# A change to a kernel

A Trainium2 kernel in raw Bass. Each change is traced through the code before it is run; then its result is given, and at the end why.

## The inputs

From the reference program:

~~~python
kernel_name = 'mk_recurrent_d1_jaxref_r8_d7aa6b'
~~~

The reference program's inputs, by name, type and shape:

~~~text
L0_attn_x: float32 [16, 512, 128]
L0_attn_conv_w: float32 [128, 1, 4]
L0_attn_conv_b: float32 [128]
L0_attn_W_r: float32 [128, 128]
L0_attn_b_r: float32 [128]
L0_attn_W_i: float32 [128, 128]
L0_attn_b_i: float32 [128]
L0_attn_log_a: float32 [128]
L0_attn_W_out: float32 [128, 128]
L0_attn_gamma: float32 [128]
L0_ffn_wqkv: float32 [2, 128, 1536]
L0_ffn_q_scale: float32 [2, 64]
L0_ffn_k_scale: float32 [2, 64]
L0_ffn_wo: float32 [2, 512, 128]
L0_ffn_ln_g: float32 [2, 128]
L0_ffn_ln_b: float32 [2, 128]
L0_ffn_w1: float32 [2, 128, 682]
L0_ffn_b1: float32 [2, 682]
L0_ffn_w2: float32 [2, 341, 128]
L0_ffn_b2: float32 [2, 128]
~~~

## The kernel

This version passes the check below. Parts that the changes do not touch are left out, as marked.

~~~python
from contextlib import ExitStack
import numpy as np
import concourse.bass as bass
from concourse import mybir
F32 = mybir.dt.float32
BF16 = mybir.dt.bfloat16
F32R = mybir.dt.float32r
ALU = mybir.AluOpType
ACT = mybir.ActivationFunctionType
AX = mybir.AxisListType.X
NB, L, D = 16, 512, 128
TPB = L // 128
NT = NB * TPB
DEPTH, HEADS, DH, WIN = 2, 8, 64, 64
INNER = HEADS * DH
# ... lines 16 to 23 left out
def program(nc, d, out):
    ctx = ExitStack()
    with ctx:
        def sb(name, shape, dt=F32):
            return ctx.enter_context(nc.sbuf_tensor(name, shape, dt))
        def sem(name):
            return ctx.enter_context(nc.semaphore(name))
        X = sb("X", [128, NB * L])
        A = sb("A", [128, NB * L])
        B = sb("B", [128, NB * L])
        wqkv = sb("wqkv", [128, 2, 3 * INNER], F32R)
        wo = sb("wo", [128, DEPTH, 4, 128])
        w1r = sb("w1r", [128, 2, 2 * HID], F32R)
        w2r = sb("w2r", [128, 2, 3, 128], F32R)
        wr = sb("wr", [128, 3, 128])
        tabl = sb("tabl", [128, 2, TPB, 2, DH])
        cols = sb("cols", [128, 32])
        gam = sb("gam", [128, 128])
        idf = sb("idf", [128, 128])
        idb = sb("idb", [128, 128], BF16)
        mask = sb("mask", [128, 4, 64], BF16)
# ... lines 45 to 51 stand in the diff
        b1g = sb("b1g", [128, 2, 3])
        ss = sb("ss", [128, 16])
        sums = sb("sums", [128, 16, 2])
        rr = sb("rr", [128, 16])
        nm = sb("nm", [128, 8])
        den = sb("den", [128, 8])
        rden = sb("rden", [128, 8])
        oT = sb("oT", [128, 4, L])
        norm = sb("norm", [128, 3 * L])
        h2, sq, rsd = (norm[:, j * L:(j + 1) * L] for j in range(3))
        hsh = sb("hsh", [128, 2, L])
        side = sb("side", [128, 3, L])
        hT = sb("hT", [128, 2, 2, L], F32R)
# ... lines 65 to 67 left out
        with ExitStack() as phase:
            t1, t2, t3, sqk = (sp_(n_, [128, 1024]) for n_ in ("t1", "t2", "t3", "sqk"))
            P, PT = (sp_(n_, [128, 8, 128]) for n_ in ("P", "PT"))
            qT = sp_("qT", [128, 4, 128])
            kT = sp_("kT", [128, 4, 5, 64])
            Vn, Vs = (sp_(n_, [128, TPB, INNER]) for n_ in ("Vn", "Vs"))
# ... lines 74 to 79 left out
        CB, BR, BI, LA = (cols[:, i:i + 1] for i in range(4))
        cw = [cols[:, 4 + j:5 + j] for j in range(4)]
        one, eps_ln, eps_rms, ln2x8, mln2, part = (cst[:, i:i + 1] for i in range(6))
        avg = part.to_broadcast([128, 128])
        ax, ez, u, dd, lnu, ru, half, nx, mx = (ab[:, i:i + 1] for i in range(9))
        hbr, hbi = ab[:, 9:10], ab[:, 10:11]
        tq = [t1, t3]
        xr = [side[:, 0, :], side[:, 1, :]]
        xnb = side[:, 2, :]
        wk = [side[:, 0, :], side[:, 1, :]]
        wraw = B[:, 0:3 * INNER]
        qs0, qs1 = B[:, 2048:2304], oT[:, 2, 0:256]
# ... lines 92 to 104 left out
        def tiles(buf):
            return buf.rearrange("p (t d) -> p t d", t=TPB)
        def heads(buf):
            return buf.rearrange("p (h e) -> p h e", e=DH)
        def hit(i, first):
            b, r = divmod(i - first, 4)
            return b if r == 0 and 0 <= b < NB else None
# ... lines 112 to 118 stand in the diff
            k = (2 * t + w) % 5
            return slice(k, k + 2) if k < 4 else slice(0, 5, 4)
        def masks(t, w):
            if t == 0 and w == 0:
                return slice(0, 2)
# ... lines 124 to 131 stand in the diff
        s_out = [sem("s_out0"), sem("s_out1")]
        s_qkv, s_vm, s_sim, s_tpq, s_tpk, s_tpp, s_av = (
            sem(n_) for n_ in ("s_qkv", "s_vm", "s_sim", "s_tpq", "s_tpk", "s_tpp", "s_av"))
        s_wo, s_mu, s_va, s_tx, s_mmo, s_ug, s_ua, s_y, s_gr, s_gi, s_te, s_b1 = (
            sem(n_) for n_ in ("s_wo", "s_mu", "s_va", "s_tx", "s_mmo", "s_ug", "s_ua", "s_y", "s_gr", "s_gi", "s_te", "s_b1"))
        s_sq, s_rr0, s_rr, s_PT, s_v, s_qk, s_o, s_e = (
            sem(n_) for n_ in ("s_sq", "s_rr0", "s_rr", "s_PT", "s_v", "s_qk", "s_o", "s_e"))
        s_x, s_sqh, s_rv, s_rs, s_ln0, s_ln, s_ez, s_lnu, s_whi, s_hnhi, s_gl, s_r, s_ti, s_w2hi, s_hxhi, s_cv0, s_h0hi = (
            sem(n_) for n_ in ("s_x", "s_sqh", "s_rv", "s_rs", "s_ln0", "s_ln", "s_ez", "s_lnu", "s_whi",
# ... lines 141 to 148 stand in the diff
            sem(n_) for n_ in ("s_hxf", "s_xf", "s_cv", "s_xi", "s_a2n", "s_hs", "s_osum", "s_eg", "s_em", "s_eo"))
        s_zero, s_nmr, s_nrm, s_add, s_tn, s_pn, s_hi, s_h, s_hnlo, s_a2, s_in, s_hxlo, s_wlo1, s_tabm1 = (
            sem(n_) for n_ in ("s_zero", "s_nmr", "s_nrm", "s_add", "s_tn", "s_pn", "s_hi", "s_h", "s_hnlo", "s_a2", "s_in", "s_hxlo", "s_wlo1", "s_tabm1"))
        def tensor(e):
            def mm(o, lhsT, rhs, start=True, stop=True):
                return e.matmul(o, lhsT, rhs, start=start, stop=stop, skip_group_check=True)
            def ln_turn(b, bank):
                e.wait_ge(s_nrm, b + 1)
                for t in range(TPB):
                    k = e.transpose(ps[:, bank, t * 128:(t + 1) * 128], xnb[:, t * 128:(t + 1) * 128], idf[:])
                k.then_inc(s_tx, 1)
# ... lines 160 to 163 left out
            def qk_proj(l, i):
                b, t = divmod(i, TPB)
                n = l * NT + i
                if n == 0:
                    e.wait_ge(s_wlo, 2)
                elif i == 0:
                    e.wait_ge(s_wlo1, 2)
                if n == 0:
                    e.wait_ge(s_h0, 2)
                elif t == 0:
                    e.wait_ge(s_h, l * NB + b)
                if n:
                    e.wait_ge(s_t2, n)
                product(ps[:, 0, :], b, t, 0)
                product(ps[:, 1, :], b, t, 1).then_inc(s_qkv, 1)
            def v_proj(l, i):
                n = l * NT + i
                b, t = divmod(i, TPB)
                if n == 0:
                    e.wait_ge(s_wlo, 3)
                elif i == 0:
                    e.wait_ge(s_wlo1, 3)
                if i >= 4:
                    e.wait_ge(s_o, n - 3)
                elif i:
                    e.wait_ge(s_v, n)
                product(ps[:, 7, :], b, t, 2).then_inc(s_vm, 1)
# ... lines 191 to 203 left out
            def turn_p(l, i):
                n = l * NT + i
                e.wait_ge(s_qk, min(n + 2, l * NT + NT))
                e.wait_ge(s_kt, min(n + 2, l * NT + NT))
# ... lines 208 to 224 left out
            def sims(l, i):
                n, t = l * NT + i, i % TPB
                e.wait_ge(s_qk, n + 1)
                e.wait_ge(s_kt, n + 1)
                if n == 0:
                    e.wait_ge(s_mask, 48)
                if n:
                    e.wait_ge(s_e, 2 * n)
                for hh, (p, _) in enumerate(HALF):
                    for w in range(2):
                        mm(ps[64 * w:64 * w + 64, 3 + hh, :].rearrange("p (c k) -> p c k", c=4), idb[p, p],
                           mask[p, masks(t, w), :].rearrange("p s k -> p (s k)").unsqueeze(1).to_broadcast([64, 4, 128]), True, False)
                for c in range(4):
                    for hh, (p, _) in enumerate(HALF):
                        for w in range(2):
                            k = mm(ps[64 * w:64 * w + 64, 3 + hh, c * 128:(c + 1) * 128].rearrange("p (s k) -> p s k", s=2),
                                   qT[p, c, 64 * w:64 * w + 64], kT[p, c, windows(t, w), :], False, True)
                        if c == 3:
                            k.then_inc(s_sim, 1)
# ... lines 244 to 269 left out
            def mean(l, b, bank):
                e.wait_ge(s_h2, 32 * (l * NB + b + 1))
# ... lines 272 to 275 left out
            def bias1(l):
                e.wait_ge(s_w1, 16 * (l + 1))
                if l:
                    e.wait_ge(s_hxf, 3 * NB)
                else:
                    e.wait_ge(s_x, 2)
# ... lines 282 to 304 left out
            def up_in(l, b, j):
# ... lines 306 to 308 left out
                elif j == 0:
                    e.wait_ge(s_wlo, 4 + l)
                    e.wait_ge(s_hnlo, m + 1)
                    e.wait_ge(s_t2, (l + 1) * NT)
# ... lines 313 to 320 left out
            def down(l, b):
                m = l * NB + b
                if b == 0:
                    e.wait_ge(s_w2lo, l + 1)
# ... lines 325 to 330 left out
                for j, (o, n) in enumerate(CH):
                    if m < 2 * NB - 1:
                        e.wait_ge(s_hxlo, 3 * m + j + 1)
                    elif j < 2:
                        e.wait_ge(s_hxlo1, j + 1)
# ... lines 336 to 339 left out
            def gates(b):
# ... lines 341 to 343 left out
                elif b == 2:
                    e.wait_ge(s_hc, NB)
                elif b == 3:
# ... lines 347 to 353 left out
            def end_turn(b):
# ... lines 355 to 357 left out
                elif b < NB - 3:
# ... lines 359 to 362 left out
                for t in range(TPB):
                    k = e.transpose(ps[:, end_bank(b), t * 128:(t + 1) * 128], x[:, t * 128:(t + 1) * 128], idf[:])
                k.then_inc(s_te, 1)
            def spin(n):
                for _ in range(n):
                    mm(ps[:, 4, :], zero[:, 0:128], zero)
            zero = P[:, 0:2, :].rearrange("p g k -> p (g k)").bitcast(BF16)
            e.wait_ge(s_zero, 1)
            spin(16)
            e.wait_ge(s_idf, 16)
# ... lines 373 to 379 stand in the diff
                for i in range(NT + 4):
                    if i == 3:
# ... lines 382 to 387 stand in the diff
                        rec_out(b, 2)
# ... lines 389 to 395 stand in the diff
                        extra = True
                    if 0 <= i - 4 < NT:
                        attend(l, i - 4)
                    if 0 < i - 2 < NT:
                        sims(l, i - 2)
# ... lines 401 to 410 left out
                    if i >= 5:
                        if not extra:
                            side_free(l, i - 1)
                        elif l == 0:
                            if i > 7:
                                e.wait_ge(s_x, hit(i, -4) + 1)
                        elif hit(i, 10) is not None:
                            e.wait_ge(s_osq, hit(i, 6) + 1)
                    if (b := hit(i, 5)) is not None:
                        e.wait_ge(s_o, l * NT + 4 * b + 2)
                        if l == 0 and b == 0:
                            e.wait_ge(s_wts, 32)
                            e.wait_ge(s_x, 2)
                        proj(l, b, 0, 2)
                    if (b := hit(i, 7)) is not None:
                        e.wait_ge(s_o, l * NT + 4 * b + 4)
                        if l == 0 and b == 0:
                            e.wait_ge(s_x, 3)
                        proj(l, b, 1, 2)
                    if (b := hit(i, 8)) is not None:
# ... lines 431 to 439 stand in the diff
                            e.wait_ge(s_xf, NB)
                            e.wait_ge(s_gl, 3 * NB)
                            e.wait_ge(s_hxf, 3 * NB)
# ... lines 443 to 453 stand in the diff
                    if l == 0 and b < NB:
                        gates(b)
# ... lines 456 to 477 left out
                        end_turn(b - 2)
        def scalar(e):
# ... lines 480 to 486 stand in the diff
                e.wait_ge(s_tx, b + 1)
# ... lines 488 to 493 stand in the diff
                w = wk[b % 2]
                e.wait_ge(s_a2n, b + 1)
                act(w, w, ACT.Ln, scale=-1.0, bias=one).then_inc(s_rt0, 1)
                e.wait_ge(s_rt0, b + 1)
                act(w, w, ACT.Exp, scale=0.5, bias=mln2).then_inc(s_rt, 1)
            def rec_square(b, bank):
# ... lines 500 to 502 left out
                act(xnb, ps[:, bank, :], ACT.Square).then_inc(s_osq, 1)
            def rec_rms():
                e.wait_ge(s_osum, NB)
                act(ro[:], ro[:], ACT.Ln, scale=1.0 / D, bias=eps_rms).then_inc(s_rms0, 1)
                e.wait_ge(s_rms0, 1)
                act(ro[:], ro[:], ACT.Exp, scale=-0.5).then_inc(s_rms, 1)
            def rec_scale(b):
                e.wait_ge(s_rms, 1)
                e.wait_ge(s_oa, b + 1)
                for t in range(TPB):
                    a = A[:, b * L + t * 128:b * L + (t + 1) * 128]
                    k = act(a, a, ACT.Copy, scale=ro[:, b, t:t + 1])
                k.then_inc(s_s, 1)
            def log_var(l, b, bank):
                m = l * NB + b
                e.wait_ge(s_va, m + 1)
                act(rsd[:], ps[:, bank, :], ACT.Ln, bias=eps_ln).then_inc(s_rv, 1)
            def root_var(l, b):
                m = l * NB + b
                e.wait_ge(s_rv, m + 1)
                act(rsd[:], rsd[:], ACT.Exp, scale=-0.5).then_inc(s_rs, 1)
# ... lines 524 to 529 left out
            def square(l, i):
                n = l * NT + i
                e.wait_ge(s_qkv, n + 1)
                if n:
                    e.wait_ge(s_ss, n)
                act(heads(sqk[:]), ps[:, 0:2, :].rearrange("p i (h e) -> p (i h) e", e=DH), ACT.Square).then_inc(s_sq, 1)
            def norm_rt(l, i):
                n = l * NT + i
                e.wait_ge(s_ss, n + 1)
                if n:
                    e.wait_ge(s_tn, n)
                act(rr[:], ss[:], ACT.Ln, scale=65536.0).then_inc(s_rr0, 1)
                e.wait_ge(s_rr0, n + 1)
                act(rr[:], rr[:], ACT.Exp, scale=-0.5, bias=ln2x8).then_inc(s_rr, 1)
# ... lines 544 to 549 left out
            def exps(l, i, s):
# ... lines 551 to 553 left out
                if n:
                    e.wait_ge(s_rd, 2 * n - 1 + s)
                e.wait_ge(s_nm, 2 * n + s + 1)
                for g in range(4 * s, 4 * s + 4):
                    k = act(P[:, g, :], ps[:, 3 + s, (g % 4) * 128:(g % 4 + 1) * 128], ACT.Exp,
                            bias=nm[:, g:g + 1], accum_out=den[:, g:g + 1])
# ... lines 560 to 571 left out
            def keep_q(l, i):
                n = l * NT + i
                e.wait_ge(s_tpq, n + 1)
                if n:
                    e.wait_ge(s_sim, 2 * n)
                act(qT[:], ps[:, 5, :].rearrange("p (c q) -> p c q", c=4), ACT.Copy).then_inc(s_qk, 1)
# ... lines 578 to 592 left out
            def gelu(l, b, j):
# ... lines 594 to 599 left out
                act(gl[j][0:n, :], ps[0:n, 3 + j, :], ACT.Gelu, bias=b1g[0:n, 1, j:j + 1]).then_inc(s_gl, 1)
            def split_hx(l, b, j):
# ... lines 602 to 605 left out
                elif b > 1:
                    e.wait_ge(s_y, m - 1)
                act(hxr[0:n, b % 2, 0, j, :], hxf[0:n, j, :], ACT.Copy).then_inc(s_hxhi, 1)
            def conv(b):
                if b == 1:
                    e.wait_ge(s_wo, 2 * NB)
                elif b:
                    e.wait_ge(s_xi, b - 1)
                act(cv[b % 2], seq(A, b), ACT.Identity, scale=cw[3], bias=CB).then_inc(s_cv0, 1)
# ... lines 615 to 620 stand in the diff
                if b > 1:
                    e.wait_ge(s_xi, b - 1)
                act(ti[b % 2], ps[:, 7, :], ACT.Tanh, scale=0.5, bias=hbi).then_inc(s_ti, 1)
            def end_turn(b):
# ... lines 625 to 627 left out
                act(ge[b % 2], ps[:, end_bank(b), :], ACT.Tanh, scale=0.5).then_inc(s_th, 1)
            def first_shift():
                act(hT[64:128, 0, :, 0:1], hsh[64:128, :, 0:1], ACT.Copy).then_inc(s_h0hi, 1)
                e.wait_ge(s_tx, 1)
                act(hT[0:64, 0, 0, :], ps[0:64, 2, :], ACT.Copy).then_inc(s_h0hi, 1)
                act(hT[64:128, 0, 0, 1:L], ps[64:128, 2, 0:L - 1], ACT.Copy).then_inc(s_h0hi, 1)
            e.preload_act_table_set(ATTN)
            e.wait_ge(s_cst, 1)
            ln_root(0)
# ... lines 637 to 646 stand in the diff
                for i in range(NT + 4):
                    if 0 <= i - 1 < NT:
                        keep_v(l, i - 1)
                    if 0 <= i - 3 < NT:
# ... lines 651 to 659 stand in the diff
                    if 0 <= i - 4 < NT:
                        keep_o(l, i - 4)
                    if 1 < i - 1 < NT:
                        norm_rt(l, i - 1)
                    if i == 0:
                        norm_rt(l, 0)
                        if l:
                            square(l, 1)
# ... lines 668 to 678 stand in the diff
                            rec_decay(b)
                        if (b := hit(i, 12)) is not None:
                            root_var(l, b)
                        for b in due(i, 1, {0: 4, 1: 6}):
                            rec_root2(b)
                        if (b := hit(i, 9)) is not None:
                            square_hc(l, b)
# ... lines 686 to 694 stand in the diff
                        if l == 0:
                            e.wait_ge(s_mask, 48)
                        act(w1r[:, 0, :], w1, ACT.Copy, scale=lcol(l, 0)).then_inc(s_whi, 1)
                    if i == 6:
                        e.wait_ge(s_w2, 16 * (l + 1))
# ... lines 700 to 705 left out
                    if i == NT + 2:
                        e.wait_ge(s_ss0, (l + 1) * NT)
# ... lines 708 to 710 left out
                    if 0 <= i - 2 < NT:
                        exps(l, i - 2, 0)
# ... lines 713 to 722 stand in the diff
                    root_var(l, NB - 2)
                    rec_rms()
                for b in range(NB + 3):
# ... lines 726 to 743 left out
                    if l == 0 and 3 <= b < 6:
                        c = b - 3
                        e.wait_ge(s_wq1, 16 * (c + 1))
# ... lines 747 to 770 left out
        def vector(e):
            def ts(o, a, s1, s2, op0, op1):
                return e.tensor_scalar(o, a, s1, s2, op0, op1)
            def ts1(o, a, s1, op0):
                return e.tensor_scalar(o, a, s1, None, op0)
            def set_decay(part):
                if part == 0:
                    e.wait_ge(s_mask, 48)
                    ts1(nx, LA, -1.0, ALU.mult).then_inc(s_dk, 1)
                    e.wait_ge(s_dk, 1)
                    ts1(mx, nx, 0.0, ALU.max)
                    e.tensor_tensor(ax, LA, nx, ALU.max).then_inc(s_dcy, 1)
                if part == 1:
                    e.wait_ge(s_ez, 1)
                    ts1(u, ez, 1.0, ALU.add).then_inc(s_dcy, 1)
                    e.wait_ge(s_dcy, 2)
                    e.reciprocal(ru, u)
                    ts1(dd, u, -1.0, ALU.add).then_inc(s_dk, 1)
                    e.wait_ge(s_dk, 2)
                    e.tensor_tensor(dd, ez, dd, ALU.subtract).then_inc(s_dk, 1)
                if part == 2:
                    e.wait_ge(s_lnu, 1)
                    e.wait_ge(s_dk, 3)
                    e.scalar_tensor_tensor(dd, dd, ru, lnu, ALU.mult, ALU.add).then_inc(s_dk, 1)
                    e.wait_ge(s_dk, 4)
                    e.tensor_tensor(dd, dd, mx, ALU.add).then_inc(s_dk, 1)
# ... lines 797 to 803 stand in the diff
                for t in range(TPB):
# ... lines 805 to 819 stand in the diff
                e.wait_ge(s_h0hi, 2)
                e.tensor_tensor(hT[0:64, 0, 1, :], ps[0:64, 2, :], hT[0:64, 0, 0, :].bitcast(F32), ALU.subtract).then_inc(s_h0, 1)
                e.wait_ge(s_h0hi, 3)
                e.tensor_tensor(hT[64:128, 0, 1, 1:L], ps[64:128, 2, 0:L - 1], hT[64:128, 0, 0, 1:L].bitcast(F32),
                                ALU.subtract).then_inc(s_h0, 1)
            def split_wqkv(c, x):
# ... lines 826 to 840 stand in the diff
                o1 = tq[i % 2].rearrange("p (i h e) -> p i h e", i=2, e=DH)
                o2 = t2.rearrange("p (i h e) -> p i h e", i=2, e=DH)
                if part == 2:
                    C = tabl[:, :, t, 0, :].unsqueeze(2).to_broadcast([128, 2, HEADS, DH])
# ... lines 845 to 848 left out
                    e.tensor_tensor(o1, qk, C, ALU.mult).then_inc(s_t2, 1)
                    return
                S, s = tabl[:, :, t, 1, :], part
                if s == 0:
# ... lines 853 to 863 stand in the diff
            def norm_sum(l, i):
                n = l * NT + i
                e.wait_ge(s_sq, n + 1)
                e.tensor_reduce(sums[:, :, 0], heads(sqk[:]), AX, ALU.add).then_inc(s_ss0, 1)
                e.wait_ge(s_ss0, n + 1)
                if n:
                    e.wait_ge(s_rr0, n)
                e.tensor_reduce(ss[:], sums[:], AX, ALU.max).then_inc(s_ss, 1)
            def row_max(l, i, s):
                n = l * NT + i
                S4 = ps[:, 3 + s, :].rearrange("p (g k) -> p g k", g=4)
                e.wait_ge(s_sim, 2 * n + s + 1)
                if n:
                    e.wait_ge(s_e, 2 * n - 1 + s)
                e.tensor_reduce(nm[:, 4 * s:4 * s + 4], S4, AX, ALU.max, negate=True).then_inc(s_nm, 1)
            def invert(l, i, s):
# ... lines 880 to 883 left out
                e.reciprocal(rden[:, 4 * s:4 * s + 4], den[:, 4 * s:4 * s + 4]).then_inc(s_rd, 1)
            def keep_k(l, i):
                n, t = l * NT + i, i % TPB
# ... lines 887 to 892 left out
                e.tensor_copy(kT[:, :, k0:k0 + 2, :], ps[:, 6, :].rearrange("p (c w q) -> p c w q", c=4, w=2)).then_inc(s_kt, 1)
            def proj_add(l, b, u, bank):
# ... lines 895 to 897 left out
                if l == 0:
                    e.wait_ge(s_xa, 16 * (b + 1))
# ... lines 900 to 906 left out
            def scale_hc(l, b):
# ... lines 908 to 911 left out
                e.tensor_tensor(hn, sq[:], rsd[:], ALU.mult).then_inc(s_hn, 1)
            def bias1(l):
                e.wait_ge(s_b1, l + 1)
                if l == 0:
                    e.wait_ge(s_mask, 48)
# ... lines 917 to 920 left out
            def rec_root(b):
                w = wk[b % 2]
                e.wait_ge(s_a2, b + 1)
                e.tensor_tensor(w, w, one.to_broadcast([128, L]), ALU.min).then_inc(s_a2n, 1)
            def rec_scan(b):
                a, r = seq(A, b), seq(B, b)
                e.wait_ge(s_in, b + 1)
                e.tensor_tensor_scan(a, r, a, 0.0, ALU.mult, ALU.add).then_inc(s_hs, 1)
            def rec_sum(b):
                e.wait_ge(s_osq, b + 1)
                e.tensor_reduce(ro[:, b, :], tiles(xnb), AX, ALU.add).then_inc(s_osum, 1)
            def rec_gamma(b, bank):
# ... lines 933 to 935 left out
                e.tensor_tensor(tiles(seq(A, b)), tiles(ps[:, bank, :]), gam[:].unsqueeze(1).to_broadcast([128, TPB, 128]),
                                ALU.mult).then_inc(s_oa, 1)
            def hidden(l, b, j):
# ... lines 939 to 945 left out
                e.scalar_tensor_tensor(hxf[0:n, j, :], ps[0:n, j, :], b1g[0:n, 0, j:j + 1], gl[j][0:n, :],
                                       ALU.add, ALU.mult).then_inc(s_hxf, 1)
            def split_last(j):
                e.wait_ge(s_hxhi, 3 * (2 * NB - 1) + j + 1)
                e.tensor_tensor(hxr[:, 1, 1, j, :], hxf[:, j, :], hxr[:, 1, 0, j, :].bitcast(F32),
                                ALU.subtract).then_inc(s_hxlo1, 1)
# ... lines 952 to 955 left out
            def conv(b):
                x, y = seq(A, b), cv[b % 2]
                for q, j in enumerate((2, 1, 0)):
# ... lines 959 to 962 left out
                    e.scalar_tensor_tensor(y[:, 3 - j:], x[:, :L - 3 + j], cw[j], y[:, 3 - j:], ALU.mult, ALU.add).then_inc(s_cv, 1)
            def gates2(b):
                e.wait_ge(s_ti, b + 1)
                e.scalar_tensor_tensor(seq(A, b), ti[b % 2], 1.0, cv[b % 2], ALU.add, ALU.mult).then_inc(s_xi, 1)
            def end_out(b):
                g, y = ge[b % 2], ps[:, end_bank(b), :]
                e.wait_ge(s_th, b + 1)
                e.scalar_tensor_tensor(y, g, 1.0, y, ALU.add, ALU.mult).then_inc(s_eg, 1)
                e.wait_ge(s_eg, b + 1)
                e.wait_ge(s_s, b + 1)
                e.tensor_tensor(y, y, seq(A, b), ALU.mult).then_inc(s_em, 1)
# ... lines 974 to 980 left out
            e.memset(hsh[64:128, :, 0:1], 0.0).then_inc(s_cst, 1)
            ln_stats(0)
            first_norm()
# ... lines 984 to 993 stand in the diff
                        invert(l, i - 3, 0)
                    if (b := hit(i, 8)) is not None:
# ... lines 996 to 1001 left out
                    else:
                        if (b := hit(i, 13)) is not None:
                            scale_hc(l, b)
                        for b in due(i, -2, {0: -1, 1: 5}):
# ... lines 1006 to 1010 left out
                    if 0 <= i - 3 < NT:
                        invert(l, i - 3, 1)
# ... lines 1013 to 1019 stand in the diff
                            rec_sum(b)
                        if (b := hit(i, 9)) is not None:
# ... lines 1022 to 1024 left out
                        for b in due(i, 3, {0: 5, 1: 8}):
# ... lines 1026 to 1029 left out
                    if 0 < i - 2 < NT:
                        row_max(l, i - 2, 0)
                    if l < i < NT:
                        rotate(l, i, 2)
                    if 0 < i - 2 < NT:
                        row_max(l, i - 2, 1)
                    if l and (b := hit(i, 5)) is not None:
# ... lines 1037 to 1053 stand in the diff
                                               ALU.mult, ALU.subtract).then_inc(s_wlo, 1)
                    if i == 7:
                        e.wait_ge(s_w2hi, l + 1)
                        e.tensor_tensor(w2r[:, 1, :, :], w2, w2r[:, 0, :, :].bitcast(F32), ALU.subtract).then_inc(s_w2lo, 1)
# ... lines 1058 to 1061 left out
                if l == 0:
                    e.wait_ge(s_gam, 16)
                    ts1(gam[:], gam[:], 0.5, ALU.mult).then_inc(s_gh, 1)
# ... lines 1065 to 1093 left out
        def gpsimd(e):
            def tt(o, a, b_, op):
                return e.tensor_tensor(o, a, b_, op)
            def add_qk(l, i):
                n = l * NT + i
                r1 = tq[i % 2]
                e.wait_ge(s_t2, n + 1)
                tt(r1[:], r1[:], t2[:], ALU.add).then_inc(s_add, 1)
            def scale_qk(l, i):
# ... lines 1103 to 1106 left out
                tt(v, v, rr[:].unsqueeze(2).to_broadcast([128, 16, DH]), ALU.mult).then_inc(s_tn, 1)
            def normalise(l, i, s):
                n = l * NT + i
                g = slice(4 * s, 4 * s + 4)
                e.wait_ge(s_rd, 2 * n + s + 1)
                tt(P[:, g, :], P[:, g, :], rden[:, g].unsqueeze(2).to_broadcast([128, 4, 128]), ALU.mult).then_inc(s_pn, 1)
# ... lines 1113 to 1122 stand in the diff
                                        ALU.mult, ALU.add)
                k.then_inc(s_nrm, 1)
            def shift_hi(l, b):
                m = l * NB + b
                e.wait_ge(s_hsh, 32 * m)
                if m > 1:
                    e.wait_ge(s_vm, 4 * m - 4)
                e.tensor_scalar(hT[:, b % 2, 0, :], hsh[:, b % 2, :], 1.0, 0.0, ALU.mult, ALU.add).then_inc(s_hi, 1)
            def shift_lo(l, b):
                m = l * NB + b
                e.wait_ge(s_hi, m)
                tt(hT[:, b % 2, 1, :], hsh[:, b % 2, :], hT[:, b % 2, 0, :].bitcast(F32), ALU.subtract).then_inc(s_h, 1)
            def rec_a2(b):
# ... lines 1136 to 1139 left out
                elif b > 1:
                    e.wait_ge(s_in, b - 1)
                tt(w, r, r, ALU.mult).then_inc(s_a2, 1)
            def rec_input(b):
                a = seq(A, b)
                e.wait_ge(s_rt, b + 1)
                tt(a, a, wk[b % 2], ALU.mult).then_inc(s_in, 1)
            def split_hn(l, b):
                m = l * NB + b
                e.wait_ge(s_hnhi, m + 1)
                tt(hnr[:, b % 2, 1, :], seq(B, b), hnr[:, b % 2, 0, :].bitcast(F32), ALU.subtract).then_inc(s_hnlo, 1)
            def split_hx(l, b, j):
                m, n = l * NB + b, CH[j][1]
                e.wait_ge(s_hxhi, 3 * m + j + 1)
                tt(hxr[0:n, b % 2, 1, j, :], hxf[0:n, j, :], hxr[0:n, b % 2, 0, j, :].bitcast(F32),
                   ALU.subtract).then_inc(s_hxlo, 1)
            def split_wqkv1(c):
                n = slice(c * 512, (c + 1) * 512)
                e.wait_ge(s_whi, 4 + c + 1)
                tt(wqkv[:, 1, n], oT[:, 2, :], wqkv[:, 0, n].bitcast(F32), ALU.subtract).then_inc(s_wlo1, 1)
            def set_tables1(i, s):
                qv = qs1.rearrange("p (i s e) -> p i s e", i=2, s=2)
                if i == 0 and s == 0:
                    e.wait_ge(s_tab, 32)
                    e.wait_ge(s_qks, 192)
                k = tt(tabl[:, i, :, s, :], tabl[:, i, :, s, :], qv[:, i, s, :].unsqueeze(1).to_broadcast([128, TPB, DH]), ALU.mult)
                if i and s:
                    k.then_inc(s_tabm1, 1)
# ... lines 1168 to 1172 left out
            for l in range(DEPTH):
                if l == 0:
                    no_tile(l)
                for i in range(NT + 4):
                    if 0 <= i - 3 < NT:
                        normalise(l, i - 3, 0)
                    for b in due(i, 2, {0: 5, 1: 7}) if l else ():
                        rec_input(b)
# ... lines 1181 to 1187 stand in the diff
                            shift_lo(l, b)
                    else:
                        if (b := hit(i, -4)) is not None:
                            shift_hi(l, b)
                        for b in due(i, -3, {0: -1, 1: 4}):
                            rec_a2(b)
                        if (b := hit(i, -1)) is not None:
# ... lines 1195 to 1202 stand in the diff
                    if l and i == 1:
                        e.wait_ge(s_y, NB)
                        no_tile(l)
# ... lines 1206 to 1225 left out
        def sync(e):
            def load_x(b, buf, k):
# ... lines 1228 to 1234 stand in the diff
                    e.dma_start(qv[:, i, 1, 32:64], d[n][l, 0:32].partition_broadcast(128)).then_inc(s_qks, 16)
            def load_w1(l):
                e.dma_start(w1, d["w1"][:, l, :]).then_inc(s_w1, 16)
            def load_w2(l):
                e.dma_start(w2, d["w2"][:, l]).then_inc(s_w2, 16)
# ... lines 1240 to 1242 left out
            def shift_h(l, b):
                m = l * NB + b
                if l == 0:
                    e.wait_ge(s_x, b + 1)
                else:
                    e.wait_ge(s_xf, b + 1)
                if m > 1:
                    e.wait_ge(s_hsh, 32 * (m - 1))
                if m > 2:
                    e.wait_ge(s_h, m - 2)
                if m:
                    shift_rows(hsh[:, b % 2, :], seq(X, b), s_hsh)
                if l == 0:
                    if b:
                        e.wait_ge(s_xa, 16 * b)
                    e.dma_start(seq(A, b), seq(X, b)).then_inc(s_xa, 16)
            def shift_h2(l, b):
                m = l * NB + b
                e.wait_ge(s_xadd, 2 * m + 2)
                if b == 0:
                    e.wait_ge(s_w2lo, l + 1)
                if m:
                    e.wait_ge(s_hc, m)
                    e.wait_ge(s_h2, 32 * m)
                shift_rows(h2, seq(X, b), s_h2)
            def shift_v(l, i):
                n, t = l * NT + i, i % TPB
                m = n // TPB
# ... lines 1271 to 1279 left out
            load_x(0, xr[0], 0)
            e.dma_start(idf[:], d["idf"]).then_inc(s_idf, 16)
# ... lines 1282 to 1289 stand in the diff
                e.dma_start(t_[:], d[n]).then_inc(s_wts, 16)
            load_w1(0)
            load_w2(0)
            e.dma_start(gam[:], d["gamma"].partition_broadcast(128)).then_inc(s_gam, 16)
            e.wait_ge(s_nrm, 1)
            load_x(2, xr[0], 0)
            shift_h(0, 0)
            for l in range(DEPTH):
                for i in range(NT + 4):
                    if (b := hit(i, 8)) is not None:
                        shift_h2(l, b)
                    if 0 <= i - 1 < NT:
                        shift_v(l, i - 1)
                    for b in due(i, -6, {0: -1, 1: -1}) if l else due(i, -4, {0: -1, **TURN}):
                        shift_h(l, b)
                        if l == 0 and b < NB - 2:
                            e.wait_ge(s_nrm, b + 1)
                            load_x(b + 2, xr[b % 2], b % 2)
                shift_h2(l, NB - 1)
                if l == 0:
                    e.wait_ge(s_wo, 2 * NB)
                    for c in range(3):
                        if c:
                            e.wait_ge(s_wlo1, c)
                        e.dma_start(oT[:, 2, :], d["wqkv"][:, 1, c * 512:(c + 1) * 512]).then_inc(s_wq1, 16)
# ... lines 1315 to 1321 left out
                else:
                    e.wait_ge(s_wo, 4 * NB)
                    for b in range(2):
                        load_x(b, xe[b], b)
                    for b in range(NB):
                        e.wait_ge(s_eo, b + 1)
                        e.dma_start(od[b], tiles(ge[b % 2])).then_inc(s_out[b % 2], 16)
                        if b + 2 < NB:
                            load_x(b + 2, xe[b % 2], b % 2)
# ... lines 1331 to 1348 left out
def constants():
# ... lines 1350 to 1357 left out
    scale = np.power(base[None, :].astype(np.float64), power[:, None].astype(np.float64))
    scale = np.concatenate([scale, scale], -1)
    cos, sin = np.cos(fr), np.sin(fr)
    sgn = np.concatenate([-np.ones(32), np.ones(32)])[None, :]
    tab = np.stack([np.stack([8 * cos * scale, 8 * sin * scale * sgn], 1),
                    np.stack([cos / scale, sin / scale * sgn], 1)], 0)
    tab = tab.reshape(2, TPB, 128, 2, DH).transpose(2, 0, 1, 3, 4).astype(f)
# ... lines 1365 to 1372 left out
def kernel(**inputs):
# ... lines 1374 to 1377 left out
    tab, mask, eye = constants()
# ... lines 1379 to 1404 left out
~~~

## The check

Each version is built for the chip and then run in the instruction-level simulator with its race detector on. The run must end, and the outputs must be finite and agree with the reference within bounds. A version can fail by a data race, a semaphore race, a deadlock, NaN or inf, wrong values, a read of memory that it has not written, or a refusal by the build. The simulator fills memory that was never written with NaN and refuses most reads of bytes that still belong to an earlier tile.

## Change 1, to the kernel above

~~~diff
--- before.py
+++ after.py
@@ -45,7 +45,7 @@
         cst = sb("cst", [128, 8])
         ab = sb("ab", [128, 16])
         st = sb("st", [128, 4, 6])
-        mv = sb("mv", [128, TPB, 2])
+        mv = sb("mv", [128, 2, TPB, 2])
         rst = sb("rst", [128, TPB])
         nmr = sb("nmr", [128, TPB])
         ro = sb("ro", [128, NB, TPB])
@@ -112,7 +112,7 @@
         def due(i, first, ramp):
             b = hit(i, first)
             return [c for c in ramp if ramp[c] == i] + ([b] if b is not None and b not in ramp else [])
-        STATS, ROOT, NORM, TURN, SHIFT = {1: 0, 2: 3}, {1: 1, 2: 4}, {1: 1, 2: 5}, {1: 1, 2: 6}, {1: 2, 2: 7}
+        STATS, ROOT, NORM, TURN, SHIFT = {1: -1, 2: 3}, {1: -1, 2: 4}, {1: -1, 2: 5}, {1: -1, 2: 6}, {1: 2, 2: 7}
         def end_bank(b):
             return 7 if b < NB - 3 else 3 + b - (NB - 3)
         def windows(t, w):
@@ -124,8 +124,8 @@
             return slice(2, 4) if (2 * t + w) % 5 < 4 else slice(1, 3)
         HALF = (slice(0, 64), 0), (slice(64, 128), 1)
         s_xin = [sem("s_xin0"), sem("s_xin1")]
-        s_idf, s_tab, s_qks, s_mask, s_wts, s_w1, s_w2, s_gam, s_wq1, s_hsh, s_h2, s_xa = (
-            sem(n_) for n_ in ("s_idf", "s_tab", "s_qks", "s_mask", "s_wts", "s_w1", "s_w2", "s_gam", "s_wq1", "s_hsh", "s_h2", "s_xa"))
+        s_idf, s_tab0, s_tab, s_qks, s_mask, s_wts, s_w1, s_w2, s_gam, s_wq1, s_hsh, s_h2, s_xa = (
+            sem(n_) for n_ in ("s_idf", "s_tab0", "s_tab", "s_qks", "s_mask", "s_wts", "s_w1", "s_w2", "s_gam", "s_wq1", "s_hsh", "s_h2", "s_xa"))
         s_wq0 = [sem(f"s_wq0{c}") for c in range(3)]
         s_vlo = [sem(f"s_vlo{t}") for t in range(TPB)]
         s_vhi = [sem(f"s_vhi{t}") for t in range(TPB)]
@@ -141,8 +141,8 @@
                                "s_hnhi", "s_gl", "s_r", "s_ti", "s_w2hi", "s_hxhi", "s_cv0", "s_h0hi"))
         s_dec, s_rt0, s_rt, s_osq, s_rms0, s_rms, s_s, s_th = (
             sem(n_) for n_ in ("s_dec", "s_rt0", "s_rt", "s_osq", "s_rms0", "s_rms", "s_s", "s_th"))
-        s_cst, s_tabm, s_t2, s_ss0, s_ss, s_nm, s_rd, s_kt, s_wlo, s_w2lo, s_h0, s_hxlo1 = (
-            sem(n_) for n_ in ("s_cst", "s_tabm", "s_t2", "s_ss0", "s_ss", "s_nm", "s_rd", "s_kt", "s_wlo", "s_w2lo", "s_h0", "s_hxlo1"))
+        s_cst, s_tabm, s_nm1, s_t2, s_ss0, s_ss, s_nm, s_rd, s_kt, s_wlo, s_w2lo, s_h0, s_hxlo1 = (
+            sem(n_) for n_ in ("s_cst", "s_tabm", "s_nm1", "s_t2", "s_ss0", "s_ss", "s_nm", "s_rd", "s_kt", "s_wlo", "s_w2lo", "s_h0", "s_hxlo1"))
         s_bn, s_st, s_dcy, s_dk, s_xadd, s_hc, s_hn, s_b1g, s_gh, s_oa = (
             sem(n_) for n_ in ("s_bn", "s_st", "s_dcy", "s_dk", "s_xadd", "s_hc", "s_hn", "s_b1g", "s_gh", "s_oa"))
         s_hxf, s_xf, s_cv, s_xi, s_a2n, s_hs, s_osum, s_eg, s_em, s_eo = (
@@ -373,7 +373,7 @@
             ln_turn(0, 2)
             spin(8)
             qk_proj(0, 0)
-            spin(6)
+            spin(12)
             for l in range(DEPTH):
                 if l:
                     e.wait_ge(s_ti, NB)
@@ -382,6 +382,12 @@
                         turn_qk(l, 1)
                     if l < i < NT:
                         qk_proj(l, i)
+                    if l == 0 and i == 1:
+                        e.wait_ge(s_x, 1)
+                        ln_turn(1, 2)
+                        v_proj(0, 0)
+                    if i == 2:
+                        sims(l, 0)
                     extra = False
                     if l and (b := hit(i, 6)) is not None:
                         side_free(l, i - 1)
@@ -389,7 +395,7 @@
                         extra = True
                     if 1 < i - 2 < NT:
                         turn_qk(l, i - 2)
-                    for b in due(i, -4, {0: -1, 1: -1, 2: TURN[2]}) if l == 0 else ():
+                    for b in due(i, -4, {0: -1, **TURN}) if l == 0 else ():
                         e.wait_ge(s_x, b)
                         side_free(l, i - 1)
                         ln_turn(b, 2)
@@ -431,9 +437,9 @@
                         mean(l, b, 2)
                     if (b := hit(i, 10)) is not None:
                         var(l, b, 2)
-                    if i < NT and (i != 1 or l == 0):
+                    if i < NT and (i > 1 or i == 1 - l):
                         v_proj(l, i)
-                    if l == 0 and i < 2:
+                    if l == 0 and i == 1:
                         spin(4)
                     if i == 1:
                         if l:
@@ -443,11 +449,6 @@
                         turn_qk(l, 0)
                         if l:
                             v_proj(l, 1)
-                        else:
-                            spin(4)
-                            e.wait_ge(s_x, 1)
-                            ln_turn(1, 2)
-                        sims(l, 0)
                 for b in range(NB + 3):
                     if 0 < b < NB:
                         up(l, b)
@@ -480,7 +481,9 @@
             act = e.activation
             def ln_root(b):
                 e.wait_ge(s_st, b + 1)
-                act(rst[:], mv[:, :, 1], ACT.Ln, bias=eps_ln).then_inc(s_ln0, 1)
+                if b:
+                    e.wait_ge(s_nrm, b)
+                act(rst[:], mv[:, b % 2, :, 1], ACT.Ln, bias=eps_ln).then_inc(s_ln0, 1)
                 e.wait_ge(s_ln0, b + 1)
                 act(rst[:], rst[:], ACT.Exp, scale=-0.5).then_inc(s_ln, 1)
             def ln_keep(b, bank):
@@ -488,6 +491,12 @@
                 if b == 0:
                     e.wait_ge(s_h0, 2)
                 act(seq(X, b), ps[:, bank, :], ACT.Copy).then_inc(s_x, 1)
+            def second_norm():
+                e.wait_ge(s_nm1, 1)
+                e.wait_ge(s_tx, 1)
+                for t in range(TPB):
+                    k = act(xnb[:, t * 128:(t + 1) * 128], tiles(xr[1])[:, t, :], ACT.Identity, scale=rst[:, t:t + 1], bias=nmr[:, t:t + 1])
+                k.then_inc(s_nrm, 1)
             def rec_decay(b):
                 act(seq(B, b), seq(B, b), ACT.Exp, scale=half, bias=half).then_inc(s_dec, 1)
             def rec_root2(b):
@@ -615,6 +624,8 @@
             def gates(b):
                 e.wait_ge(s_gr, b + 1)
                 e.wait_ge(s_hnlo, b + 1)
+                if b == 0:
+                    e.wait_ge(s_dcy, 3)
                 act(seq(B, b), ps[:, 7, :], ACT.Tanh, scale=0.5, bias=hbr).then_inc(s_r, 1)
             def gates2(b):
                 e.wait_ge(s_gi, b + 1)
@@ -637,10 +648,13 @@
             for c in range(3):
                 if c == 2:
                     first_shift()
+                    square(0, 0)
                 e.wait_ge(s_wq0[c], 16)
                 act(wqkv[:, 0, c * 512:(c + 1) * 512], wraw[:, c * 512:(c + 1) * 512], ACT.Copy).then_inc(s_whi, 1)
-            square(0, 0)
             ln_keep(0, 2)
+            ln_root(1)
+            second_norm()
+            square(0, 1)
             for l in range(DEPTH):
                 if l:
                     e.preload_act_table_set(ATTN)
@@ -651,9 +665,7 @@
                         exps(l, i - 3, 1)
                     if 0 < i - 2 < NT:
                         keep_q(l, i - 2)
-                    if l == 0 and i == ROOT[1]:
-                        ln_root(1)
-                    if l < i < NT:
+                    if 1 < i < NT:
                         square(l, i)
                     if (b := hit(i, 11)) is not None:
                         log_var(l, b, 2)
@@ -668,11 +680,11 @@
                     if l == 0:
                         if (b := hit(i, 11)) is not None:
                             root_var(l, b)
-                        for b in due(i, -4, {0: -1, 1: -1, 2: TURN[2]}):
+                        for b in due(i, -4, {0: -1, **TURN}):
                             ln_keep(b, 2)
                         if (b := hit(i, 10)) is not None:
                             square_hc(l, b)
-                        for b in due(i, -6, {0: -1, 1: -1, 2: ROOT[2]}):
+                        for b in due(i, -6, {0: -1, **ROOT}):
                             ln_root(b)
                     else:
                         for b in due(i, -4, {0: 1, 1: 3}):
@@ -686,9 +698,9 @@
                         if (b := hit(i, 6)) is not None:
                             rec_square(b, 2)
                     if i == 1:
-                        keep_q(l, 0)
                         if l == 0:
                             ln_keep(1, 2)
+                        keep_q(l, 0)
                         norm_rt(l, 1)
                     if i == 5:
                         e.wait_ge(s_w1, 16 * (l + 1))
@@ -713,10 +725,10 @@
                     if l == 0 and i == NT + 1:
                         e.wait_ge(s_tx, NB)
                         conv(0)
-                    if l == 0 and i == 9:
+                    if l == 0 and i == NT + 1:
                         e.wait_ge(s_dcy, 1)
                         act(ez, ax, ACT.Exp, scale=-1.0).then_inc(s_ez, 1)
-                    if l == 0 and i == 10:
+                    if l == 0 and i == NT + 2:
                         e.wait_ge(s_dcy, 2)
                         act(lnu, u, ACT.Ln).then_inc(s_lnu, 1)
                 if l:
@@ -797,7 +809,7 @@
                     e.wait_ge(s_dk, 5)
                     ts1(half, dd, -4.0, ALU.mult)
                     ts1(hbr, BR, 0.5, ALU.mult)
-                    ts1(hbi, BI, 0.5, ALU.mult)
+                    ts1(hbi, BI, 0.5, ALU.mult).then_inc(s_dcy, 1)
             def ln_stats(b):
                 xb = tiles(xr[b % 2])
                 e.wait_ge(s_xin[b % 2], 16 * (b // 2 + 1))
@@ -805,15 +817,15 @@
                     k = e.bn_stats(st[:, t, :], xb[:, t, :])
                 k.then_inc(s_bn, 1)
                 e.wait_ge(s_bn, b + 1)
-                if b:
-                    e.wait_ge(s_nrm, b)
+                if b > 1:
+                    e.wait_ge(s_nrm, b - 1)
                 for t in range(TPB):
-                    k = e.bn_aggr(mv[:, t, :], st[:, t, :])
+                    k = e.bn_aggr(mv[:, b % 2, t, :], st[:, t, :])
                 k.then_inc(s_st, 1)
             def first_norm():
                 e.wait_ge(s_ln, 1)
                 for t in range(TPB):
-                    k = ts(xnb[:, t * 128:(t + 1) * 128], tiles(xr[0])[:, t, :], mv[:, t, 0:1], rst[:, t:t + 1],
+                    k = ts(xnb[:, t * 128:(t + 1) * 128], tiles(xr[0])[:, t, :], mv[:, 0, t, 0:1], rst[:, t:t + 1],
                            ALU.subtract, ALU.mult)
                 k.then_inc(s_nrm, 1)
             def first_rest():
@@ -826,15 +838,17 @@
                 n = slice(c * 512, (c + 1) * 512)
                 e.wait_ge(s_whi, c + 1)
                 e.tensor_tensor(wqkv[:, 1, n], x, wqkv[:, 0, n].bitcast(F32), ALU.subtract).then_inc(s_wlo, 1)
-            def set_tables(qs):
-                qv = qs.rearrange("p (i s e) -> p i s e", i=2, s=2)
-                e.wait_ge(s_tab, 16)
-                e.wait_ge(s_qks, 96)
-                for i in range(2):
-                    for s in range(2):
-                        k = e.tensor_tensor(tabl[:, i, :, s, :], tabl[:, i, :, s, :],
-                                            qv[:, i, s, :].unsqueeze(1).to_broadcast([128, TPB, DH]), ALU.mult)
-                k.then_inc(s_tabm, 1)
+            def set_tables(t):
+                qv = qs0.rearrange("p (i s e) -> p i s e", i=2, s=2)
+                if t:
+                    e.wait_ge(s_tab, 16)
+                else:
+                    e.wait_ge(s_tab0, 16)
+                    e.wait_ge(s_qks, 96)
+                e.tensor_tensor(tabl[:, :, t, :, :], tabl[:, :, t, :, :], qv, ALU.mult).then_inc(s_tabm, 1)
+            def second_mean():
+                e.wait_ge(s_ln, 2)
+                e.scalar_tensor_tensor(nmr[:], mv[:, 1, :, 0], -1.0, rst[:], ALU.mult, ALU.mult).then_inc(s_nm1, 1)
             def rotate(l, i, part):
                 n, t = l * NT + i, i % TPB
                 qk = ps[:, 0:2, :].rearrange("p i (h e) -> p i h e", e=DH)
@@ -853,11 +867,10 @@
                     e.wait_ge(s_sq, n + 1)
                     if n:
                         e.wait_ge(s_add, n)
-                    if i == 0:
-                        if l:
-                            e.wait_ge(s_tabm1, 1)
-                        else:
-                            e.wait_ge(s_tabm, 1)
+                    if l and i == 0:
+                        e.wait_ge(s_tabm1, 1)
+                    elif l == 0 and i < TPB:
+                        e.wait_ge(s_tabm, i + 1)
                 e.tensor_tensor(o2[:, :, :, 32 * s:32 * s + 32], qk[:, :, :, 32 - 32 * s:64 - 32 * s],
                                 S[:, :, 32 * s:32 * s + 32].unsqueeze(2).to_broadcast([128, 2, HEADS, 32]),
                                 ALU.mult)
@@ -984,10 +997,11 @@
             for c in range(2):
                 split_wqkv(c, wraw[:, c * 512:(c + 1) * 512])
             first_rest()
-            set_tables(qs0)
-            split_wqkv(2, wraw[:, 1024:1536])
+            set_tables(0)
+            ln_stats(1)
             for p in range(3):
                 rotate(0, 0, p)
+            second_mean()
             for l in range(DEPTH):
                 for i in range(NT + 4):
                     if 0 <= i - 3 < NT:
@@ -1013,7 +1027,7 @@
                     if l == 0:
                         if (b := hit(i, 12)) is not None:
                             scale_hc(l, b)
-                        for b in due(i, -7, {0: -1, 1: -1, 2: STATS[2]}):
+                        for b in due(i, -7, {0: -1, **STATS}):
                             ln_stats(b)
                     else:
                         if (b := hit(i, 8)) is not None:
@@ -1037,17 +1051,21 @@
                         proj_add(l, b, 0, 2)
                     if i == 1:
                         keep_k(l, 0)
+                    if i == 2:
+                        row_max(l, 0, 0)
+                        row_max(l, 0, 1)
                     if i < NT and (i or not l):
                         norm_sum(l, i)
-                    if i == 1:
-                        row_max(l, 0, 0)
-                        row_max(l, 0, 1)
-                    if l == 0 and i == STATS[1]:
-                        ln_stats(1)
+                    if l == 0 and i == 0:
+                        split_wqkv(2, wraw[:, 1024:1536])
+                        set_tables(1)
+                    if l == 0 and i == 1:
+                        set_tables(2)
+                        set_tables(3)
                     if l and i == 3:
                         rec_root(0)
-                    if l == 0 and 9 <= i < 12:
-                        set_decay(i - 9)
+                    if l == 0 and i > NT:
+                        set_decay(i - NT - 1)
                     if i == 6:
                         e.wait_ge(s_whi, 4 * l + 4)
                         e.scalar_tensor_tensor(w1r[:, 1, :], w1, lcol(l, 0), w1r[:, 0, :].bitcast(F32),
@@ -1113,10 +1131,10 @@
             def ln_apply(b):
                 xb = tiles(xr[b % 2])
                 e.wait_ge(s_ln, b + 1)
-                tt(nmr[:], mv[:, :, 0], rst[:], ALU.mult).then_inc(s_nmr, 1)
-                e.wait_ge(s_nmr, 2 * b - 1)
+                tt(nmr[:], mv[:, b % 2, :, 0], rst[:], ALU.mult).then_inc(s_nmr, 1)
+                e.wait_ge(s_nmr, 2 * b - 3)
                 e.tensor_scalar(nmr[:], nmr[:], -1.0, None, ALU.mult).then_inc(s_nmr, 1)
-                e.wait_ge(s_nmr, 2 * b)
+                e.wait_ge(s_nmr, 2 * b - 2)
                 e.wait_ge(s_tx, b)
                 for t in range(TPB):
                     k = e.tensor_scalar(xnb[:, t * 128:(t + 1) * 128], xb[:, t, :], rst[:, t:t + 1], nmr[:, t:t + 1],
@@ -1181,7 +1199,7 @@
                     if 0 <= i - 3 < NT:
                         normalise(l, i - 3, 1)
                     if l == 0:
-                        for b in due(i, -5, {0: -1, 1: -1, 2: NORM[2]}):
+                        for b in due(i, -5, {0: -1, **NORM}):
                             ln_apply(b)
                         for b in due(i, -3, {0: -1, 1: -1, 2: SHIFT[2]}):
                             shift_hi(l, b)
@@ -1195,8 +1213,6 @@
                             shift_lo(l, b)
                     if 0 <= i - 1 < NT:
                         scale_qk(l, i - 1)
-                    if l == 0 and i == NORM[1]:
-                        ln_apply(1)
                     if l == 0 and i == SHIFT[1]:
                         shift_hi(0, 1)
                         shift_lo(0, 1)
@@ -1228,7 +1244,10 @@
                 e.dma_start(tiles(buf), xd[b]).then_inc(s_xin[k], 16)
             def load_tables(l, qs):
                 qv = qs.rearrange("p (i s e) -> p i s e", i=2, s=2)
-                e.dma_start(tabl[:], d["tab"]).then_inc(s_tab, 16)
+                if l:
+                    e.dma_start(tabl[:], d["tab"]).then_inc(s_tab, 16)
+                else:
+                    e.dma_start(tabl[:, :, 0], d["tab"][:, :, 0]).then_inc(s_tab0, 16)
                 for i, n in enumerate(("q_scale", "k_scale")):
                     e.dma_start(qv[:, i, 0, :], d[n][l].partition_broadcast(128)).then_inc(s_qks, 16)
                     e.dma_start(qv[:, i, 1, 0:32], d[n][l, 32:64].partition_broadcast(128)).then_inc(s_qks, 16)
@@ -1282,8 +1301,9 @@
             for c in range(3):
                 if c == 2:
                     load_tables(0, qs0)
+                    load_x(1, xr[1], 1)
                 e.dma_start(wraw[:, c * 512:(c + 1) * 512], d["wqkv"][:, 0, c * 512:(c + 1) * 512]).then_inc(s_wq0[c], 16)
-            load_x(1, xr[1], 1)
+            e.dma_start(tabl[:, :, 1:], d["tab"][:, :, 1:]).then_inc(s_tab, 16)
             for t_, n in ((idb, "idb"), (mask, "mask"), (cols, "cols")):
                 e.dma_start(t_[:], d[n]).then_inc(s_mask, 16)
             for t_, n in ((wo, "wo"), (wr, "wr")):
~~~

### Trace

1. Hunks in diff order.
- `mv` becomes `[128, 2, TPB, 2]`.
- Entry 1 of STATS, ROOT, NORM and TURN goes to -1; `SHIFT` keeps `1: 2`.
- Semaphores `s_tab0` and `s_nm1` are new.
- PE: `spin(12)`; `ln_turn(1, 2)` moves up within i=1 and `v_proj(0, 0)` moves to i=1, `sims(l, 0)` to i=2; the ramp is `{0: -1, **TURN}`; `v_proj` has a new condition; the old tail at i=1 is removed.
- ACT: `ln_root` waits on `s_nrm`; `second_norm` is new; `gates` waits `s_dcy` 3; the prologue is reordered; `square` runs from i=2; ramps change; the `ez`/`lnu` steps move to NT+1 and NT+2.
- DVE: a third `s_dcy` increment; `mv` indexing; `set_tables(t)`; `second_mean`; per-tile `s_tabm` waits; `row_max(l, 0)` at i=2; `split_wqkv(2)`, `set_tables(1..3)` and `set_decay` move.
- Pool: `ln_apply` counts; `NORM` ramp; the call of `ln_apply(1)` is removed.
- Sync: the table load is split over `s_tab0` and `s_tab`; `load_x(1)` is issued earlier.

2. `mv` slots. `ln_stats(b)` writes slot b%2 after `s_nrm` >= b-1 when b > 1. For b=2 that is 1, the first norm, which read slot 0. For b=3 it is 2, the norm of b=1. Slot reuse closes on `e.wait_ge(s_nrm, b - 1)`. `rst` is single: `ln_root(b)` waits `s_nrm` >= b, so its previous reader has finished.

3. `nmr` for b=1. Who writes it before `second_norm` reads? `second_mean` waits `s_ln` 2 and increments `s_nm1`; `second_norm` waits `s_nm1` 1. `xnb` is free because of `e.wait_ge(s_tx, 1)`. The next writer, `ln_apply(2)`, waits `s_ln` 3, which follows `ln_root(2)` and its `s_nrm` 2. Its own counts are 2*2-3 = 1 and 2*2-2 = 2, matching the first two `s_nmr` increments now that b=1 makes none.

4. `s_nrm` has three incrementing engines. DVE gives 1. ACT gives 2 only after `s_tx` 1, and the transposes behind that waited on `s_nrm` 1. Pool gives 3 after `s_ln` 3. The increments are chained, so no wait is met by the wrong one.

5. Prologue order on ACT: chunks 0 and 1, `first_shift`, `square(0, 0)`, chunk 2, `ln_keep(0, 2)`, `ln_root(1)`, `second_norm`, `square(0, 1)`. `square(0, 0)` waits `s_qkv` 1; PE needs `s_wlo` 2 and `s_h0` 2, and both follow from chunks 0, 1 and `first_shift`. DVE `rotate(0, 0)` then has `s_sq` 1 and `s_tabm` 1. `second_mean` has `s_ln` 2 from `ln_root(1)`, whose `s_st` 2 comes from `ln_stats(1)` ahead of the rotates. `square(0, 1)` needs `s_qkv` 2 (PE `qk_proj(0, 1)`, after `s_t2` 1) and `s_ss` 1 (DVE `norm_sum(0, 0)` at i=0). Nothing circular appears here.

6. PE at i=1: `s_x` 1, `s_nrm` 2, then `v_proj(0, 0)` with `s_wlo` 3, which `split_wqkv(2)` supplies at DVE i=0. `v_proj(0, 1)` waits `s_v` 1, from `keep_v(0, 0)` at ACT i=1. For l=1 the condition gives i=0 and i >= 2, with the explicit call at i=1. Each tile is projected once.

7. `spin(4)` at i=1 writes bank 4 before `sims(0, 0)` at i=2 on the same engine, and matmuls start and complete in program order by the Trainium skill's TensorE page. `P` is first overwritten by `exps`, which waits `s_nm`, itself behind `s_sim`. The zero operand is safe.

8. Tables. `tabl[:, :, t, :, :]` and `qv` are both [128, 2, 2, 64]. `s_tabm` reaches 1 in the prologue, 2 at i=0 and 4 at i=1; `rotate(0, i)` needs i+1, and 2, 3, 4 are met at i = 1, 2, 3. `s_tab` totals 16 + 16 = 32, as `set_tables1` expects.

9. Decay. `set_decay(i - NT - 1)` runs for i = NT+1..NT+3, parts 0, 1, 2; ACT answers at NT+1 and NT+2. `gates(0)` waits `s_dcy` 3, from the `hbi` write. These counts agree.

10. Every reader of the altered ramps has to be listed. On ACT, `ln_root` and `ln_keep` skip b=1, and explicit calls (`ln_root(1)` in the prologue, `ln_keep(1, 2)` at i=1) replace them. PE has an explicit `ln_turn(1, 2)`. DVE has an explicit `ln_stats(1)`. Pool's `ln_apply(1)` is replaced by `second_norm`. One reader of `TURN` lies outside the diff, on sync: `due(i, -4, {0: -1, **TURN})`, calling `shift_h(l, b)` and `load_x(b + 2, ...)`.

11. Is b=1 still reached on sync? Before, `TURN[1]` was 1, so `due` gave c=1 at i=1. Now the ramp is `{0: -1, 1: -1, 2: 6}`. At i=0, `hit(0, -4)` is divmod(4, 4) = (1, 0), so b=1, but `b not in ramp` drops it. `ramp[c] == i` would need i = -1, and `range(NT + 4)` starts at 0. The prologue calls only `shift_h(0, 0)` and `load_x(2, xr[0], 0)`. The printed sync text from there to the end of this loop has no elision, so `shift_h(0, 1)` is never issued for l=0, nor is `load_x(3, xr[1], 1)`.

12. Consequence on sync. `shift_h(0, 0)` has m=0 and makes no `s_hsh` increment, because of `if m:`. The next call is `shift_h(0, 2)` at i=6 with m=2. It executes `e.wait_ge(s_hsh, 32 * (m - 1))`, that is 32. Increments of `s_hsh` come from `shift_rows` in `shift_h` alone among the printed lines, and the call for m=1 is gone. The value stays 0 and the sync queue stops.

13. Consequence on Pool. At i == SHIFT[1] = 2, `shift_hi(0, 1)` waits `s_hsh` >= 32*1. It never comes, so Pool stops even earlier. Could a later call supply it? Only `shift_h(0, 2)`, itself blocked on the same count. PE `qk_proj(0, 4)` needs `s_h` 1, which `shift_lo(0, 1)` never gives. `ln_stats(3)` would also lack its second `s_xin[1]` increment.

14. Ranking. Steps 2 to 9 leave no earlier race or bad operand in the printed lines. The missing sync trip for b=1 is certain on every schedule, since it follows from static Python loops. The forecast is that Pool waits at `shift_hi(0, 1)` and sync at `shift_h(0, 2)` for an `s_hsh` of 32 that nobody produces, and the run stops in a deadlock.

Verdict before the run: it deadlocks (chance of passing: 3 in 100).

### Result

The version deadlocked.

~~~text
DeadlockException: Deadlock detected!
simulate(): machine quiescent with 27 timeline(s) still parked — deadlock:
  core 0 I-12224: parked on SemWait { wait: SyncWait { sync_type: semaphore, id: 133, ant_name: Some("s_tpp"), wait_mode: sem_ge_imm, wait_value: Some(1), wait_reg: None }, receive_overhead_ns: 8 }
  core 0 I-18128: parked on SemWait { wait: SyncWait { sync_type: semaphore, id: 216, ant_name: Some("s_add"), wait_mode: sem_ge_imm, wait_value: Some(3), wait_reg: None }, receive_overhead_ns: 11 }
  core 0 I-213: parked on SemWait { wait: SyncWait { sync_type: semaphore, id: 218, ant_name: Some("s_pn"), wait_mode: sem_ge_imm, wait_value: Some(1), wait_reg: None }, receive_overhead_ns: 29 }
  core 0 I-22776: parked on SemWait { wait: SyncWait { sync_type: semaphore, id: 112, ant_name: Some("s_hsh"), wait_mode: sem_ge_imm, wait_value: Some(32), wait_reg: None }, receive_overhead_ns: 35 }
[cut]
~~~

## Trying a fix

Steps 11 to 13 found it: the message's fourth printed line parks on `s_hsh` for 32. The waits for `s_tpp` 1, `s_add` 3 and `s_pn` 1 likely follow; the rest is cut. Sync must again make its trip for b=1 at i=1, since the prologue covers only the norm.

~~~diff
--- before.py
+++ after.py
@@ -1321,5 +1321,5 @@
                     if 0 <= i - 1 < NT:
                         shift_v(l, i - 1)
-                    for b in due(i, -6, {0: -1, 1: -1}) if l else due(i, -4, {0: -1, **TURN}):
+                    for b in due(i, -6, {0: -1, 1: -1}) if l else due(i, -4, {0: -1, 1: 1, 2: TURN[2]}):
                         shift_h(l, b)
                         if l == 0 and b < NB - 2:
~~~

At i=1 sync calls `shift_h(0, 1)` after `s_x` 2, which `ln_keep(1, 2)` gives, then `load_x(3, xr[1], 1)` after `s_nrm` 2, the norm that last read `xr[1]`. That supplies `s_hsh` 32 and the second `s_xin[1]` load, and no other trip moves. The remaining risk is a race or count that the early stop hid, such as the moved decay, or one in the left-out lines. The printed counts close, so passing is likely. Chance of passing: 85 in 100.

The patched version passed the check.

The run confirms that restoring sync's b=1 trip at i=1 ends the deadlock and that the moved stages agree under this check; the patched version was not run on a chip. This cures the fault, brings back only the restored trip with its own waits, and gives up no part of the change. The try's "the prologue covers only the norm" is too narrow: it also has `load_x(1, xr[1], 1)`, `ln_stats(1)` and `ln_root(1)`. Its "likely" rests on left-out lines.

## Why change 1 failed

The deciding rule is the code's own: `due` returns a block named in the ramp only when `ramp[c] == i`, and the block's regular turn is then discarded. Before the change `TURN[1]` was 1, an index that `range(NT + 4)` reaches, so the unchanged sync line issued the b=1 trip. A chip would wait likewise, since the next printed call that could raise `s_hsh`, `shift_h(0, 2)`, stands behind sync's own wait for 32; not run.

The trace in hindsight. The forecast of a deadlock was right. Step 11 decided it by running `due` for the unchanged sync reader of `TURN`; steps 12 and 13 gave the count. Their deciding points hold, though step 11's "calls only" passes over `load_x(0, xr[0], 0)` and `load_x(1, xr[1], 1)`, which do not make the missing trip. Pool's wait at i = 2 fits the message's line on `s_hsh`. That sync itself gets as far as `shift_h(0, 2)` at i = 6, as steps 12 and 14 have it, is not shown: `shift_v` comes earlier in the loop with its waits left out, and the printed message names no engine. Step 6's `s_v` from `keep_v` rests on left-out lines, as does step 12's `shift_rows`, whose body is not printed. The patched version, which differs only in sync's ramp, passed, and so bears out the remaining closures under this check.

To carry over. When a shared schedule table is given an entry meaning "never in this loop", list every reader of that table, including those outside the diff, and run each for the dropped index to see that a call still needed is made, by that reader's own ramp or elsewhere.
